# A change to a kernel

A Trainium2 kernel in raw Bass for eight cores. Each change is traced through the code before it is run; then its result is given, and at the end why.

## The inputs

From the reference program:

~~~python
kernel_name = 'mk_seq_preln_d1_jaxref_2048_43f538'
~~~

The reference program's inputs, by name, type and shape, before any split over the cores:

~~~text
L0_attn_x: float32 [4, 2048, 2048]
L0_attn_w_dq: float32 [2048, 768]
L0_attn_g_q: float32 [768]
L0_attn_w_uq: float32 [768, 3072]
L0_attn_w_dkv: float32 [2048, 512]
L0_attn_w_kr: float32 [2048, 64]
L0_attn_g_kv: float32 [512]
L0_attn_w_uk: float32 [512, 2048]
L0_attn_w_uv: float32 [512, 2048]
L0_attn_w_o: float32 [2048, 2048]
L0_ffn_wq_gate: int32 [5632, 2048]
L0_ffn_s_gate: float32 [5632]
L0_ffn_wq_up: int32 [5632, 2048]
L0_ffn_s_up: float32 [5632]
L0_ffn_wq_down: int32 [2048, 5632]
L0_ffn_s_down: float32 [2048]
~~~

## The kernel

This version passes the check below. Parts that the changes do not touch are left out, as marked.

~~~python
import math
import numpy as np
import ml_dtypes
import concourse.bass as bass
import concourse.mybir as mybir
from concourse.bass_utils import run_bass_kernel_spmd
F32 = mybir.dt.float32
BF16 = mybir.dt.bfloat16
I32 = mybir.dt.int32
AF = mybir.ActivationFunctionType
ALU = mybir.AluOpType
AX = mybir.AxisListType
S = 2048
DM = 2048
H = 16
NOPE = 128
RD = 64
VD = 128
QL = 768
KVL = 512
HID = 5632
NQ = 1024
NT = 16
SCALE = float(1.0 / math.sqrt(192.0))
LN_EPS = 1e-5
RMS_EPS = 1e-6
MAGIC = 8388608.0
NH = HID // 128
TOP = 229344
BASE = TOP - 200 * 1024
STG = 3
RING = 6
AHEAD = 4
UNITS = 24
NU = H * UNITS
KRING = 4
LOOK = 3
ROOT_BITS = float(0x1FBD1DF5)
C_HI = 6.28125
C_MID = float(np.float32(2 * np.pi - C_HI))
C_LO = float(np.float64(2 * np.pi) - np.float64(C_HI) - np.float64(np.float32(C_MID)))
INV2PI = float(1.0 / (2 * np.pi))
LOG1E4_32 = float(np.log(10000.0) / 32.0)
class Count:
    def __init__(self, nc, name, table):
        self.guard = nc.semaphore(name)
        self.h = self.guard.__enter__()
        self.name, self.table, self.n = name, table, 0
    def up(self, *key, by=1):
        self.n += by
        self.table[(self.name,) + key] = self.n
        return self.h, by
    def dma(self, *key):
        return self.up(*key, by=16)
    def also(self, *key):
        self.table[(self.name,) + key] = self.n
    def at(self, *key):
        return self.h, self.table.get((self.name,) + key, 1)
    def now(self):
        return self.h, self.n
class Alloc:
    def __init__(self, nc):
        self.nc = nc
        self.guards = {}
        self.order = {}
        self.k = 0
    def put(self, name, g):
        t = g.__enter__()
        self.guards[name] = g
        self.order[name] = self.k
        self.k += 1
        return t
    def sb(self, name, shape, dt, side=None):
        return self.put(name, self.nc.sbuf_tensor("%s__%d" % (name, self.k), shape, dt, side=side))
    def ps(self, name, shape, dt=F32):
        return self.put(name, self.nc.psum_tensor("%s__%d" % (name, self.k), shape, dt))
    def free(self, *names):
        for name in sorted(names, key=lambda n: -self.order[n]):
            self.guards.pop(name).__exit__(None, None, None)
            self.order.pop(name)
class Mem:
    pass
def dram(nc):
    d = Mem()
    def inp(name, shape, dt=F32):
        return nc.dram_tensor(name, shape, dt, kind="ExternalInput").ap()
    d.x_own = inp("x_own", [NQ, DM])
    d.x_oth = inp("x_oth", [NQ, DM])
    d.pos = inp("pos", [128, NT])
    d.second = inp("second", [128, 1])
    d.w_kvr = inp("w_kvr", [128, 16, KVL + RD])
    d.w_cq = inp("w_cq", [128, 16, QL])
    d.g_q_b = inp("g_q_b", [128, QL])
    d.g_kv_b = inp("g_kv_b", [128, KVL])
    d.w_uq_pe = inp("w_uq_pe", [128, 6, 1024])
    d.w_uq_no = inp("w_uq_no", [2, 128, 6, 1024])
    d.w_uk = inp("w_uk", [4, 128, 4, 512])
    d.w_uv = inp("w_uv", [128, 4, H * VD])
    d.w_o = inp("w_o", [H * VD, DM])
    d.wg = inp("wg", [NH, 128, DM], I32)
    d.s_gate_t = inp("s_gate_t", [128, NH])
    d.wu = inp("wu", [NH, 128, DM], I32)
    d.s_up_t = inp("s_up_t", [128, NH])
    d.wd = inp("wd", [4, 11, 128, 2048], I32)
    d.s_down_b = inp("s_down_b", [128, DM])
    d.y_out = nc.dram_tensor("y", [NQ, DM], F32, kind="ExternalOutput").ap()
    d.x1_scr = nc.dram_tensor("x1_scr", [NQ, DM], F32, kind="Internal").ap()
    return d
def memory(nc):
    al, m = Alloc(nc), Mem()
    m.al = al
    sb, ps = al.sb, al.ps
    def at(name, shape, dt, kb):
        return nc.alloc_sbuf_tensor_at(name, shape, dt, offset=BASE + int(kb * 1024))
    m.ones_mat = sb("ones_mat", [128, 128], BF16)
    m.iden = sb("iden", [128, 128], BF16)
    m.pick = sb("pick", [128, 143], BF16)
    m.mask = sb("mask", [128, 64], BF16)
    m.epsln = sb("epsln", [128, 1], F32)
    m.epsrms = sb("epsrms", [128, 1], F32)
    m.sgate_c = sb("sgate_c", [128, NH], F32)
    m.sup_c = sb("sup_c", [128, NH], F32)
    m.pos = sb("pos", [128, NT], F32)
    m.second = sb("second", [128, 1], F32)
    m.invf = sb("invf", [128, 32], F32)
    m.invfr = sb("invfr", [128, 32], F32)
    m.st = [sb("st%d" % i, [128, 32], F32) for i in range(3)]
    m.st2 = [sb("st2%d" % i, [128, 32], F32) for i in range(2)]
    m.rs = [sb("rs%d" % i, [128, 8], F32) for i in range(2)]
    m.qs = sb("qs", [128, 8, 16], BF16)
    m.qsf = sb("qsf", [128, 2, 16], F32)
    m.kmx = sb("kmx", [16, 32], F32)
    m.ra = sb("ra", [128, 4, 32], F32)
    m.bnd = sb("bnd", [16, NQ], BF16)
    m.kvn = [sb("kvn%d" % i, [128, KVL + RD], BF16) for i in range(2)]
    m.x = [at("x%d" % i, [128, DM], F32, 8 * i if i < 4 else 140 + 8 * (i - 4)) for i in range(6)]
    m.ta, m.tk, m.t1, m.t2 = [at("trig%d" % i, [128, NT, 32], F32, 32 + 2 * i) for i in range(4)]
    m.cqn = [at("cqn%d" % i, [128, QL], BF16, 156 + 1.5 * i) for i in range(2)]
    m.gq = at("gq", [128, QL], F32, 159)
    m.idif = at("idif", [128, 128], F32, 46)
    m.mdif = at("mdif", [128, 64], F32, 46.5)
    m.v = at("v", [128, H, 16, VD], BF16, 0)
    m.wo_sb = at("wo_sb", [128, 16, DM], BF16, 0)
    m.kvT = at("kvT", [128, 4, S], BF16, 64)
    m.kpe = at("kpe", [65, S], BF16, 80)
    m.cqT = at("cqT", [128, 6, NQ], BF16, 84)
    m.cos = at("cos", [128, NT, 32], F32, 96)
    m.sin = at("sin", [128, NT, 32], F32, 98)
    m.wcq = at("wcq", [128, 16, QL], BF16, 100)
    m.wq = [at("wq%d" % i, [128, 6, 1024], BF16, 100 + 12 * i) for i in range(3)]
    m.wuv = at("wuv", [128, 4, H * VD], BF16, 124)
    m.h = [at("h%d" % i, [128, DM], BF16, 164 + 4 * i) for i in range(2)]
    m.hT = [at("hT%d" % i, [128, 16, 128], BF16, 172 + 4 * i) for i in range(2)]
    m.gkv = at("gkv", [128, KVL], F32, 198)
    m.wkvr = at("wkvr", [128, 16, KVL + RD], BF16, 180)
    m.qa = at("qa", [128, 32, 32], F32, 152)
    m.qb = at("qb", [128, 32, 32], F32, 156)
    m.qr = [at("qr%d" % i, [128, H, 2, 32], BF16, 160 + 2 * i) for i in range(2)]
    m.qrs = [at("qrs%d" % i, [128, H, RD], BF16, 164 + 2 * i) for i in range(2)]
    m.qsq = [at("qsq%d" % i, [128, 512], BF16, 96 + 2 * i) for i in range(2)]
    m.q = at("q", [128, H, NQ], BF16, 136)
    m.qpe = at("qpe", [65, H, NQ], BF16, 168)
    m.kno = [at("kno%d" % i, [128, S], BF16, 84 + 4 * i) for i in range(KRING)]
    m.p = [at("p%d" % i, [128, 512], BF16, 108 + i) for i in range(4)]
    m.rec = [at("rec%d" % i, [128, 512], F32, 112 + 2 * i) for i in range(2)]
    m.ksq = at("ksq", [128, S], BF16, 116)
    m.kpe_sq = at("kpe_sq", [64, S], BF16, 120)
    m.wuk = [at("wuk%d" % i, [128, 4, 512], BF16, 100 + 4 * i) for i in range(2)]
    m.qn = at("qn", [16, NQ], F32, 132)
    m.x1t = [at("x1t%d" % i, [128, DM], F32, 64 + 8 * i) for i in range(2)]
    m.x1r = [at("x1r%d" % i, [128, 512], F32, 64 + 2 * i) for i in range(4)]
    m.y1 = [at("y1%d" % i, [128, 512], F32, 72 + 2 * i) for i in range(4)]
    m.h2 = [at("h2%d" % i, [128, DM], BF16, (80, 196)[i]) for i in range(2)]
    m.gate = [at("gate%d" % i, [128, NQ], BF16, 80 + 2 * i) for i in range(2)]
    m.h2T = at("h2T", [128, 16, NQ], BF16, 84)
    m.ring = [at("ring%d" % i, [128, 2048], BF16, 116 + 4 * i if i < 5 else 192) for i in range(RING)]
    m.act = [at("act%d" % i, [128, NQ], BF16, 2 * i if i < 32 else 136 + 2 * (i - 32)) for i in range(NH)]
    m.sdbc = at("sdbc", [128, DM], F32, 160)
    m.stg = [at("stg%d" % i, [128, 2048], I32, 168 + 8 * i) for i in range(STG)]
    m.ps_h = ps("ps_h", [128, 16, 128], BF16)
    m.ps_kv = ps("ps_kv", [128, 512])
    m.ps_v = [ps("ps_v%d" % i, [128, 512]) for i in range(2)]
    m.ps_cq = ps("ps_cq", [128, 1024])
    m.ps_t = ps("ps_t", [128, 8, 128], BF16)
    al.free("ps_t", "ps_cq", "ps_v1", "ps_v0", "ps_kv", "ps_h")
    m.ps_nq = ps("ps_nq", [128, 1024])
    m.ps_q = [ps("ps_q%d" % i, [128, 512]) for i in range(2)]
    m.ps_qp = ps("ps_qp", [128, 32, 32])
    m.ps_qt = ps("ps_qt", [64, 16, 128], BF16)
    al.free("ps_qt", "ps_qp")
    m.ps_q += [ps("ps_q%d" % i, [128, 512]) for i in (2, 3)]
    m.ps_k = [ps("ps_k%d" % i, [128, 512]) for i in range(2)]
    al.free("ps_k1", "ps_k0", "ps_q3", "ps_q2", "ps_q1", "ps_q0", "ps_nq")
    m.ps_s = [ps("ps_s%d" % i, [128, 512]) for i in range(3)]
    m.ps_cx = [ps("ps_cx%d" % i, [128, 512]) for i in range(2)]
    m.ps_sm = [ps("ps_sm%d" % i, [128, 512]) for i in range(2)]
    m.ps_f = ps("ps_f", [128, 512])
    al.free("ps_f", "ps_sm1", "ps_sm0", "ps_cx1", "ps_cx0", "ps_s2", "ps_s1", "ps_s0")
    m.ps_o = [ps("ps_o%d" % i, [128, 512]) for i in range(6)]
    m.ps_t2 = ps("ps_t2", [128, 16, 128], BF16)
    al.free("ps_t2", *["ps_o%d" % i for i in range(6)])
    m.ps_gate, m.ps_up = [], []
    for i in range(2):
        m.ps_gate.append(ps("ps_gate%d" % i, [128, 1024]))
        m.ps_up.append(ps("ps_up%d" % i, [128, 1024]))
    al.free("ps_gate0", "ps_gate1", "ps_up0", "ps_up1")
    m.ps_y = [ps("ps_y%d" % i, [128, 512]) for i in range(8)]
    return m
class Signals:
    def __init__(self, nc, table):
        self.every = []
        def c(name):
            self.every.append(Count(nc, name, table))
            return self.every[-1]
        self.pe, self.dve, self.act, self.pool = c("pe_done"), c("dve_done"), c("act_done"), c("pool_done")
        self.pos_in, self.gkv_in, self.small = c("pos_in"), c("gkv_in"), c("small_in")
        self.x_in = [c("x_in%d" % i) for i in range(6)]
        self.xr_in = [c("xr_in%d" % i) for i in range(2)]
        self.wkvr_in = [c("wkvr_in%d" % i) for i in range(4)]
        self.wcq_in = [c("wcq_in%d" % i) for i in range(4)]
        self.wuv_in = c("wuv_in")
        self.wq_in = [c("wq_in%d" % i) for i in range(3)]
        self.wuk_in = [c("wuk_in%d" % i) for i in range(2)]
        self.bound_in = c("bound_in")
        self.wo_in = [c("wo_in%d" % i) for i in range(16)]
        self.x1_out = [c("x1_out0"), c("x1_out1")]
        self.stg_in = [c("stg_in%d" % i) for i in range(STG)]
        self.s_down_in = c("s_down_in")
        self.x1_in = [c("x1_in%d" % i) for i in range(4)]
        self.y_out = [c("y_out%d" % i) for i in range(4)]
    def leave(self):
        for c in reversed(self.every):
            c.guard.__exit__(None, None, None)
def x_slot(n):
    return n % 4 if n < 8 else 4 + n % 2
def kv_bank(m, n):
    return m.ps_v[0] if n < 8 and n % 2 else m.ps_kv
def turned_count(s, n):
    return s.act if n < 8 else s.dve
def head_of(u):
    return u // UNITS
def slot_of(u):
    return 0 if u % UNITS < 8 else 1
def block_of(u):
    return u % UNITS if u % UNITS < 8 else u % UNITS - 8
def first_of(u):
    return u % UNITS in (0, 8)
def last_of(u):
    return u % UNITS in (7, UNITS - 1)
def pass_of(u):
    return 2 * head_of(u) + slot_of(u)
def is_masked(u):
    return slot_of(u) == 0 or block_of(u) >= 8
def start_of(u):
    return 64 * (block_of(u) % 8) if is_masked(u) else 0
def key_step(u):
    r = u % UNITS
    return r // 2 if head_of(u) < H - LOOK and r in (1, 3, 5, 7) else None
def norm_step(u):
    r = u % UNITS
    return (r - 10) // 2 if head_of(u) < H - LOOK and r in (10, 12, 14, 16) else None
def key_count(s, h, n):
    return s.act if n % 2 or h >= LOOK else s.dve
def sync_program(e, d, m, s):
    def rows(n):
        src = d.x_oth if n < 8 else d.x_own
        e.dma_start(out=m.x[x_slot(n)][:, :], in_=src[(n % 8) * 128:(n % 8 + 1) * 128, :]).then_inc(*s.x_in[x_slot(n)].dma(n))
    rows(0)
    e.dma_start(out=m.pos[:, :], in_=d.pos).then_inc(*s.pos_in.dma("positions"))
    rows(1)
    e.dma_start(out=m.gkv[:, :], in_=d.g_kv_b).then_inc(*s.gkv_in.dma("g kv"))
    for n in range(2, NT):
        if 4 <= n < 8:
            e.wait_ge(*s.act.at("h", n - 4))
        elif n >= 10:
            e.wait_ge(*s.act.at("h", n - 2))
        rows(n)
        if n == 5:
            for out_t, in_t in ((m.second[:, :], d.second), (m.gq[:, :], d.g_q_b),
                                (m.sgate_c[:, :], d.s_gate_t), (m.sup_c[:, :], d.s_up_t)):
                e.dma_start(out=out_t, in_=in_t).then_inc(*s.small.dma("constants"))
    for h in range(H):
        e.wait_ge(*s.dve.at("bound", h))
        e.dma_start(out=m.qpe[64:65, h, :], in_=m.bnd[h:h + 1, :]).then_inc(*s.bound_in.dma(h))
    sync_second(e, d, m, s)
def gpsimd_program(e, d, m, s):
    pool = s.pool
    e.iota(m.invfr[:, :], [[1, 32]], base=0, channel_multiplier=0,
           allow_small_or_imprecise_dtypes=True).then_inc(*pool.up("iota freq"))
    e.iota(m.idif[:, :], [[-1, 128]], base=0, channel_multiplier=1,
           allow_small_or_imprecise_dtypes=True).then_inc(*pool.up("iota identity"))
    e.iota(m.mdif[:, :], [[1, 64]], base=0, channel_multiplier=-1,
           allow_small_or_imprecise_dtypes=True).then_inc(*pool.up("iota mask"))
    for i in range(4):
        e.dma_start(out=m.wkvr[:, 4 * i:4 * i + 4, :], in_=d.w_kvr[:, 4 * i:4 * i + 4, :]).then_inc(*s.wkvr_in[i].dma("kvr"))
    e.wait_ge(*s.pe.at("kv", 0))
    for i in range(4):
        e.dma_start(out=m.wcq[:, 4 * i:4 * i + 4, :], in_=d.w_cq[:, 4 * i:4 * i + 4, :]).then_inc(*s.wcq_in[i].dma("cq"))
    e.wait_ge(*s.pe.at("kv", 5))
    e.dma_start(out=m.wuv[:, :, :], in_=d.w_uv).then_inc(*s.wuv_in.dma("uv"))
    e.wait_ge(*s.pe.at("projected", NT - 1))
    e.dma_start(out=m.wq[0][:, :, :], in_=d.w_uq_pe).then_inc(*s.wq_in[0].dma("pe"))
    e.dma_start(out=m.wq[1][:, :, :], in_=d.w_uq_no[0, :, :, :]).then_inc(*s.wq_in[1].dma("no", 0))
    e.wait_ge(*s.pe.at("v", 63))
    e.dma_start(out=m.wq[2][:, :, :], in_=d.w_uq_no[1, :, :, :]).then_inc(*s.wq_in[2].dma("no", 1))
    qa = m.qa[:, :, :].rearrange("p (h two) f -> p h two f", two=2)
    qb = m.qb[:, :, :].rearrange("p (h two) f -> p h two f", two=2)
    for t in range(8):
        b = t % 2
        e.wait_ge(*s.dve.at("q products", t))
        if t >= 2:
            e.wait_ge(*s.pe.at("q turned", t - 2))
            e.wait_ge(*s.act.at("q pe squares", t - 2))
        e.tensor_tensor(m.qr[b][:, :, 0, :], qa[:, :, 0, :], qb[:, :, 1, :], ALU.subtract).then_inc(*pool.up("q lower", t))
        e.tensor_tensor(m.qr[b][:, :, 1, :], qa[:, :, 1, :], qb[:, :, 0, :], ALU.add).then_inc(*pool.up("q rotated", t))
    e.wait_ge(*s.pe.at("q pe", 7))
    for g in range(2):
        e.dma_start(out=m.wuk[g][:, :, :], in_=d.w_uk[g, :, :, :]).then_inc(*s.wuk_in[g].dma(g))
    def key_squares(h, n):
        e.wait_ge(*key_count(s, h, n).at("k", h, n))
        if h:
            e.wait_ge(*s.pe.at("k norms", h - 1, n))
        sl = slice(n * 512, (n + 1) * 512)
        e.tensor_tensor(m.ksq[:, sl], m.kno[h % KRING][:, sl], m.kno[h % KRING][:, sl], ALU.mult).then_inc(*pool.up("k squares", h, n))
    for h in range(LOOK):
        for n in range(4):
            key_squares(h, n)
    for i in range(NU + 2):
        if i < NU and is_masked(i):
            a0 = start_of(i)
            e.wait_ge(*s.act.at("exp", i))
            e.tensor_tensor(m.p[i % 4][:, a0:a0 + 64], m.p[i % 4][:, a0:a0 + 64], m.mask[:, :], ALU.mult).then_inc(*pool.up("masked", i))
        if i >= 4 and key_step(i - 4) is not None:
            key_squares(head_of(i - 4) + LOOK, key_step(i - 4))
        if i >= 2 and (i - 2) % UNITS == 20:
            h = head_of(i - 2)
            if h:
                e.wait_ge(*s.pe.at("values", h * UNITS - 1))
                e.dma_start(out=m.wo_sb[:, h - 1, :], in_=d.w_o[(h - 1) * 128:h * 128, :]).then_inc(*s.wo_in[h - 1].dma("o"))
            if h in (3 - LOOK, 7 - LOOK):
                g = 2 if h == 3 - LOOK else 3
                e.wait_ge(*s.pe.at("k", 4 * g - 5, 3))
                e.dma_start(out=m.wuk[g % 2][:, :, :], in_=d.w_uk[g, :, :, :]).then_inc(*s.wuk_in[g % 2].dma(g))
    e.wait_ge(*s.pe.at("values", NU - 1))
    e.dma_start(out=m.wo_sb[:, H - 1, :], in_=d.w_o[(H - 1) * 128:H * 128, :]).then_inc(*s.wo_in[H - 1].dma("o"))
    gpsimd_second(e, d, m, s)
def tensor_program(t, d, m, s):
    pe = s.pe
    def turn(n):
        t.wait_ge(*s.act.at("h", n))
        if n == 0:
            t.wait_ge(*s.dve.at("identity"))
        else:
            t.wait_ge(*s.dve.at("hT", n - 1))
            t.wait_ge(*s.act.at("hT", n - 1))
        for c in range(16):
            i = t.transpose(m.ps_h[:, c, :], m.h[n % 2][:, c * 128:(c + 1) * 128], m.iden[:, :])
            if c in (7, 15):
                i.then_inc(*pe.up("turned", n, c // 8))
    def project_kv(n):
        t.wait_ge(*s.dve.at("hT", n))
        t.wait_ge(*s.act.at("hT", n))
        if n >= 2:
            t.wait_ge(*s.dve.at("kv", n - 2 if n < 9 else n - 1))
        for c in range(16):
            if n == 0 and c % 4 == 0:
                t.wait_ge(*s.wkvr_in[c // 4].at("kvr"))
            i = t.matmul(kv_bank(m, n)[:, :], m.hT[n % 2][:, c, :], m.wkvr[:, c, 0:KVL], start=(c == 0), stop=(c == 15))
        i.then_inc(*pe.up("kv", n))
    def project_rest(n):
        hT = m.hT[n % 2]
        if n:
            t.wait_ge(*s.dve.at("k rotated", n - 1))
        if n >= 8:
            if n > 8:
                t.wait_ge(*s.dve.at("cq", n - 1))
            for c in range(16):
                if n == 8 and c % 4 == 0:
                    t.wait_ge(*s.wcq_in[c // 4].at("cq"))
                t.matmul(m.ps_cq[:, 0:512], hT[:, c, :], m.wcq[:, c, 0:512], start=(c == 0), stop=(c == 15))
                t.matmul(m.ps_cq[:, 512:QL], hT[:, c, :], m.wcq[:, c, 512:QL], start=(c == 0), stop=(c == 15))
        for c in range(16):
            i = t.matmul(m.ps_cq[:, QL:QL + RD], hT[:, c, :], m.wkvr[:, c, KVL:KVL + RD], start=(c == 0), stop=(c == 15))
        i.then_inc(*pe.up("projected", n))
    def turn_kv(n):
        t.wait_ge(*s.dve.at("kv", n))
        t.wait_ge(*s.dve.at("k rotated", n))
        if n > 8:
            t.wait_ge(*s.dve.at("cqT", n - 1))
        elif n:
            t.wait_ge(*s.act.at("kvT", n - 1))
        for c in range(4):
            t.transpose(m.ps_t[:, c, :], m.kvn[n % 2][:, c * 128:(c + 1) * 128], m.iden[:, :])
        t.transpose(m.ps_t[0:64, 4, :], m.kvn[n % 2][:, KVL:KVL + RD], m.iden[:, :]).then_inc(*pe.up("kv turned", n))
    def turn_cq(n):
        t.wait_ge(*s.dve.at("cq", n))
        t.wait_ge(*s.dve.at("kvT", n))
        for c in range(6):
            i = t.transpose(m.ps_t[:, c, :], m.cqn[n % 2][:, c * 128:(c + 1) * 128], m.iden[:, :])
        i.then_inc(*pe.up("cq turned", n))
    def values(pair, part):
        t.wait_ge(*s.dve.at("kvT", 8 + pair))
        if pair == 0:
            t.wait_ge(*s.wuv_in.at("uv"))
        kc = 2 * pair + part
        for hg in range(4):
            n = kc * 4 + hg
            if n >= 2:
                t.wait_ge(*(s.act if n % 2 else s.dve).at("v", n - 2))
            for c in range(4):
                i = t.matmul(m.ps_v[n % 2][:, :], m.kvT[:, c, kc * 128:(kc + 1) * 128], m.wuv[:, c, hg * 512:(hg + 1) * 512],
                             start=(c == 0), stop=(c == 3))
            i.then_inc(*pe.up("v", n))
    turn(0)
    for n in range(8):
        turn(n + 1)
        project_kv(n)
        project_rest(n)
        if n:
            turn_kv(n - 1)
    for n in range(8, NT):
        if n + 1 < NT:
            turn(n + 1)
        turn_kv(n - 1)
        project_kv(n)
        if n >= 10:
            values(n - 10, 0)
        project_rest(n)
        if n > 8:
            turn_cq(n - 1)
        if n >= 10:
            values(n - 10, 1)
    turn_kv(NT - 1)
    values(6, 0)
    values(6, 1)
    turn_cq(NT - 1)
    values(7, 0)
    values(7, 1)
    def rotated_part(n):
        if n:
# ... lines 441 to 451 left out
    def turn_queries(n):
        t.wait_ge(*s.pool.at("q rotated", n))
        if n:
            t.wait_ge(*s.act.at("q pe", n - 1))
        rows = m.qr[n % 2][:, :, :, :].rearrange("p h two f -> p h (two f)")
        for h in range(H):
            i = t.transpose(m.ps_qt[:, h, :], rows[:, h, :], m.iden[:, :])
        i.then_inc(*pe.up("q turned", n))
# ... lines 460 to 480 left out
    def query_norms(h):
        for n in range(2):
            t.wait_ge(*s.act.at("q squares", h, n))
            t.matmul(m.ps_nq[:, n * 512:(n + 1) * 512], m.pick[:, 15 - h:143 - h], m.qsq[n][:, :],
                     start=(h == 0), stop=(h == H - 1)).then_inc(*pe.up("q norms", h, n))
# ... lines 486 to 495 left out
    def project_keys(h, n, out):
        g = h // 4
        if h % 4 == 0 and n == 0:
            t.wait_ge(*s.wuk_in[g % 2].at(g))
        for c in range(4):
            i = t.matmul(out, m.wuk[g % 2][:, c, (h % 4) * 128:(h % 4 + 1) * 128], m.kvT[:, c, n * 512:(n + 1) * 512],
                         start=(c == 0), stop=(c == 3))
        i.then_inc(*pe.up("k", h, n))
    def key_norms(h, n, out):
        t.wait_ge(*s.pool.at("k squares", h, n))
        t.wait_ge(*s.act.at("k pe squares"))
        sl = slice(n * 512, (n + 1) * 512)
        t.matmul(out, m.pick[:, 15 - h:143 - h], m.ksq[:, sl], start=True, stop=False)
        t.matmul(out, m.pick[0:64, 15 - h:143 - h], m.kpe_sq[:, sl], start=False, stop=True).then_inc(*pe.up("k norms", h, n))
    def first_keys(h):
        for n in range(4):
            j = 4 * h + n
            if j == 0:
                t.wait_ge(*s.act.at("q pe", 7))
            if j >= 2:
                t.wait_ge(*key_count(s, (j - 2) // 4, j % 2).at("k", (j - 2) // 4, (j - 2) % 4))
            project_keys(h, n, m.ps_k[j % 2][:, :])
    def first_norms(h):
        for n in range(4):
            if h:
                t.wait_ge(*s.dve.at("k max", h - 1, n))
            key_norms(h, n, m.ps_q[n][:, :])
# ... lines 523 to 530 left out
    first_norms(LOOK - 1)
    for i in range(NU + 2):
        if i < NU:
            h, sl, kc, a0 = head_of(i), slot_of(i), block_of(i), start_of(i)
            if i % UNITS == 0:
                t.wait_ge(*s.bound_in.at(h))
            if i >= 3:
# ... lines 538 to 542 left out
            t.matmul(m.ps_s[i % 3][:, a0:512], m.kpe[:, kc * 128:(kc + 1) * 128],
                     m.qpe[:, h, sl * 512 + a0:(sl + 1) * 512], start=False, stop=True).then_inc(*pe.up("scores", i))
        if i < 2:
            continue
# ... lines 547 to 566 left out
        t.matmul(m.ps_sm[b][:, a0:512], m.ones_mat[:, :], m.p[u % 4][:, a0:512], start=first_of(u),
                 stop=last_of(u)).then_inc(*pe.up("values", u))
    tensor_second(t, d, m, s)
def vector_program(v, d, m, s):
    dve = s.dve
    def after():
        v.wait_ge(*dve.now())
# ... lines 574 to 612 left out
    def turned_left(n):
        v.wait_ge(*s.pe.at("turned", n, 0))
        if n >= 2:
            v.wait_ge(*s.pe.at("projected", n - 2))
        v.tensor_copy(m.hT[n % 2][:, 0:8, :], m.ps_h[:, 0:8, :]).then_inc(*dve.up("hT", n))
    def kv_rows(n):
        rs = m.rs[n % 2]
        v.wait_ge(*s.act.at("kv dev", n))
        v.reciprocal(rs[:, 4:5], rs[:, 2:3]).then_inc(*dve.up("kv rdev", n))
        after()
        if n >= 2:
            v.wait_ge(*s.pe.at("kv turned", n - 2))
        v.scalar_tensor_tensor(m.kvn[n % 2][:, 0:KVL], kv_bank(m, n)[:, :], rs[:, 4:5], m.gkv[:, :],
                               ALU.mult, ALU.mult).then_inc(*dve.up("kv", n))
    def rotate_key(n):
        v.wait_ge(*(s.act.at("cq dev", n) if n >= 8 else s.pe.at("projected", n)))
        kr = m.ps_cq[:, QL:QL + RD].rearrange("p (two f) -> p two f", two=2)
        v.tensor_tensor(m.ra[:, 0:2, :], kr, m.cos[:, n, :].unsqueeze(1).to_broadcast([128, 2, 32]), ALU.mult).then_inc(*dve.up("k cos", n))
        v.tensor_tensor(m.ra[:, 2:4, :], kr, m.sin[:, n, :].unsqueeze(1).to_broadcast([128, 2, 32]), ALU.mult).then_inc(*dve.up("k sin", n))
        after()
        v.tensor_sub(m.kvn[n % 2][:, KVL:KVL + 32], m.ra[:, 0, :], m.ra[:, 3, :]).then_inc(*dve.up("k lower", n))
        v.tensor_add(m.kvn[n % 2][:, KVL + 32:KVL + 64], m.ra[:, 1, :], m.ra[:, 2, :]).then_inc(*dve.up("k rotated", n))
    def cq_rows(n):
        rs = m.rs[n % 2]
        v.reciprocal(rs[:, 5:6], rs[:, 3:4]).then_inc(*dve.up("cq rdev", n))
        after()
        if n >= 10:
            v.wait_ge(*s.pe.at("cq turned", n - 2))
        v.scalar_tensor_tensor(m.cqn[n % 2][:, :], m.ps_cq[:, 0:QL], rs[:, 5:6], m.gq[:, :],
                               ALU.mult, ALU.mult).then_inc(*dve.up("cq", n))
    def cq_columns(n):
        v.wait_ge(*s.pe.at("cq turned", n))
        v.tensor_copy(m.cqT[:, :, (n - 8) * 128:(n - 7) * 128], m.ps_t[:, 0:6, :]).then_inc(*dve.up("cqT", n))
    def value_rows(n):
        kc, hg = n // 4, n % 4
        v.wait_ge(*s.pe.at("v", n))
        v.tensor_copy(m.v[:, hg * 4:(hg + 1) * 4, kc, :], m.ps_v[0][:, :].rearrange("p (h f) -> p h f", h=4)).then_inc(*dve.up("v", n))
# ... lines 650 to 702 left out
    def query_sums(n):
        v.wait_ge(*s.act.at("q pe squares", n))
        v.reduce_sum(m.qsf[:, n % 2, :], m.qrs[n % 2][:, :, :], AX.X).then_inc(*dve.up("q pe sums of", n))
        after()
        v.tensor_copy(m.qs[:, n, :], m.qsf[:, n % 2, :]).then_inc(*dve.up("q pe sums", n))
    def query_rows(h):
        v.wait_ge(*s.pe.at("q", 2 * h))
        v.tensor_copy(m.q[:, h, 0:512], m.ps_q[0 if h < 8 else (2 * h) % 4][:, :]).then_inc(*dve.up("q", 2 * h))
# ... lines 711 to 724 left out
    def key_rows(h, n, ps):
        v.wait_ge(*s.pe.at("k", h, n))
        v.tensor_copy(m.kno[h % KRING][:, n * 512:(n + 1) * 512], ps).then_inc(*dve.up("k", h, n))
    def key_max(h, n, ps):
        v.wait_ge(*s.pe.at("k norms", h, n))
        v.reduce_max(m.kmx[:, n:n + 1], ps, AX.X).then_inc(*dve.up("k max", h, n))
# ... lines 731 to 746 left out
    def first_bound(h):
        for n in range(4):
            key_max(h, n, m.ps_q[n][0:16, :])
        bound(h)
# ... lines 751 to 756 left out
    def normalise(p):
        h, sl, b = p // 2, p % 2, p % 2
        v.wait_ge(*s.pe.at("values", h * UNITS + (UNITS - 1 if sl else 7)))
        v.reciprocal(m.rec[b][:, :], m.ps_sm[b][:, :]).then_inc(*dve.up("one over sum", p))
        after()
        v.scalar_tensor_tensor(m.q[:, h, sl * 512:(sl + 1) * 512], m.ps_cx[b][:, :], 1.0, m.rec[b][:, :],
                               ALU.mult, ALU.mult).then_inc(*dve.up("ctx", p))
    for u in range(NU):
        h = head_of(u)
        if last_of(u):
# ... lines 767 to 773 left out
def kv_columns(copy, e, m, s, count, n):
    off, c0 = (64, n * 256) if n < 8 else (0, (n - 8) * 256)
    e.wait_ge(*s.pe.at("kv turned", n))
    copy(m.kvT[:, :, c0:c0 + 256].rearrange("p c (b k) -> p c b k", b=2)[:, :, :, off:off + 64],
         m.ps_t[:, 0:4, :].rearrange("p c (b k) -> p c b k", b=2)).then_inc(*count.up("kvT rows", n))
    copy(m.kpe[0:64, c0:c0 + 256].rearrange("p (b k) -> p b k", b=2)[:, :, off:off + 64],
         m.ps_t[0:64, 4, :].rearrange("p (b k) -> p b k", b=2)).then_inc(*count.up("kvT", n))
def scalar_program(a, d, m, s):
    act = s.act
    def after():
        a.wait_ge(*act.now())
# ... lines 785 to 788 left out
    def deviation(n):
        st = m.st[n % 3]
        a.wait_ge(*s.dve.at("var", n))
        a.activation(st[:, 26:27], st[:, 25:26], AF.Sqrt, bias=m.epsln[:, 0:1]).then_inc(*act.up("dev", n))
    def normalise(n):
        st = m.st[n % 3]
        a.wait_ge(*s.dve.at("shift", n))
        if n >= 2:
            a.wait_ge(*s.pe.at("turned", n - 2, 1))
        a.activation(m.h[n % 2][:, :], m.x[x_slot(n)][:, :], AF.Identity, bias=st[:, 28:29], scale=st[:, 27:28]).then_inc(*act.up("h", n))
    def turned_right(n):
        a.wait_ge(*s.pe.at("turned", n, 1))
        if n >= 2:
            a.wait_ge(*s.pe.at("projected", n - 2))
        a.activation(m.hT[n % 2][:, 8:16, :], m.ps_h[:, 8:16, :], AF.Copy).then_inc(*act.up("hT", n))
    def copy(out, in_):
        return a.activation(out, in_, AF.Copy)
    def kv_root(n):
        rs = m.rs[n % 2]
        a.wait_ge(*s.pe.at("kv", n))
        if n >= 2:
            a.wait_ge(*s.pe.at("kv turned", n - 2))
        a.activation(m.kvn[n % 2][:, 0:KVL], kv_bank(m, n)[:, :], AF.Square, accum_out=rs[:, 0:1]).then_inc(*act.up("kv squares", n))
        after()
        a.activation(rs[:, 2:3], rs[:, 0:1], AF.Sqrt, scale=1.0 / KVL, bias=m.epsrms[:, 0:1]).then_inc(*act.up("kv dev", n))
    def cq_root(n):
        rs = m.rs[n % 2]
        a.wait_ge(*s.pe.at("projected", n))
        if n >= 10:
            a.wait_ge(*s.pe.at("cq turned", n - 2))
        a.activation(m.cqn[n % 2][:, :], m.ps_cq[:, 0:QL], AF.Square, accum_out=rs[:, 1:2]).then_inc(*act.up("cq squares", n))
        after()
        a.activation(rs[:, 3:4], rs[:, 1:2], AF.Sqrt, scale=1.0 / QL, bias=m.epsrms[:, 0:1]).then_inc(*act.up("cq dev", n))
    def value_rows(n):
        kc, hg = n // 4, n % 4
        a.wait_ge(*s.pe.at("v", n))
        a.activation(m.v[:, hg * 4:(hg + 1) * 4, kc, :], m.ps_v[1][:, :].rearrange("p (h f) -> p h f", h=4), AF.Copy).then_inc(*act.up("v", n))
# ... lines 826 to 830 left out
    a.wait_ge(*s.dve.at("sine squared"))
    a.activation(m.t2[:, :, :], m.t1[:, :, :], AF.Sqrt, bias=1.0, scale=-1.0).then_inc(*act.up("trig"))
    for n in range(8):
        turned_right(n + 1)
        deviation(n + 2)
        normalise(n + 2)
        kv_root(n)
        if n:
            kv_columns(copy, a, m, s, act, n - 1)
    kv_columns(copy, a, m, s, act, 7)
    for n in range(8, NT):
        if n + 1 < NT:
            turned_right(n + 1)
        if n + 2 < NT:
            deviation(n + 2)
        j = (n - 10) * 8
        if n >= 10:
            value_rows(j + 1)
        kv_root(n)
        if n >= 10:
            value_rows(j + 3)
        if n + 2 < NT:
            normalise(n + 2)
        cq_root(n)
        if n >= 10:
            value_rows(j + 5)
            value_rows(j + 7)
    for j in range(49, 64, 2):
        value_rows(j)
    def rotated_squares(n):
        a.wait_ge(*s.pool.at("q rotated", n))
        if n >= 2:
            a.wait_ge(*s.dve.at("q pe sums", n - 2))
        a.activation(m.qrs[n % 2][:, :, :], m.qr[n % 2][:, :, :, :].rearrange("p h two f -> p h (two f)"),
                     AF.Square).then_inc(*act.up("q pe squares", n))
    def rotated_columns(n):
        a.wait_ge(*s.pe.at("q turned", n))
        a.activation(m.qpe[0:64, :, n * 128:(n + 1) * 128], m.ps_qt[:, :, :], AF.Copy).then_inc(*act.up("q pe", n))
    def query_rows(h):
        a.wait_ge(*s.pe.at("q", 2 * h + 1))
        a.activation(m.q[:, h, 512:1024], m.ps_q[1 if h < 8 else (2 * h + 1) % 4][:, :], AF.Copy).then_inc(*act.up("q", 2 * h + 1))
        for n in (1, 0):
            if n:
                after()
            else:
                a.wait_ge(*s.dve.at("q", 2 * h))
            if h:
                a.wait_ge(*s.pe.at("q norms", h - 1, n))
            a.activation(m.qsq[n][:, :], m.q[:, h, n * 512:(n + 1) * 512], AF.Square).then_inc(*act.up("q squares", h, n))
    for n in range(8):
        if n:
            rotated_squares(n - 1)
        query_rows(n)
        if n:
            rotated_columns(n - 1)
    rotated_squares(7)
    rotated_columns(7)
    a.wait_ge(*s.dve.at("q pe sums", 7))
    for h in range(8, H):
        query_rows(h)
    def key_rows(h, n, ps):
        a.wait_ge(*s.pe.at("k", h, n))
        a.activation(m.kno[h % KRING][:, n * 512:(n + 1) * 512], ps, AF.Copy).then_inc(*act.up("k", h, n))
    for h in range(LOOK):
        for n in (1, 3):
            key_rows(h, n, m.ps_k[1][:, :])
        if h == 0:
            a.activation(m.kpe_sq[:, :], m.kpe[0:64, :], AF.Square).then_inc(*act.up("k pe squares"))
            a.wait_ge(*s.pe.at("q norms", H - 1, 1))
            a.activation(m.qn[:, :], m.ps_nq[0:16, :], AF.Sqrt).then_inc(*act.up("q length"))
    for i in range(NU + 2):
        if i < NU:
            a0 = start_of(i)
            a.wait_ge(*s.pe.at("scores", i))
            if i >= 4:
                a.wait_ge(*s.pe.at("values", i - 4))
            a.activation(m.p[i % 4][:, a0:512], m.ps_s[i % 3][:, a0:512], AF.Exp, scale=SCALE).then_inc(*act.up("exp", i))
        if i >= 2 and key_step(i - 2) is not None:
            key_rows(head_of(i - 2) + LOOK, key_step(i - 2), m.ps_f[:, :])
    scalar_second(a, d, m, s)
def ring_free(s, i):
    return s.pe.at("used", i - RING)
def sync_second(e, d, m, s):
    def weights(i):
        if i == 0:
            e.wait_ge(*s.pe.at("values", NU - 1))
        if i >= STG:
            e.wait_ge(*s.dve.at("cast", i - STG))
        if i < 2 * NH:
            src = (d.wg if i % 2 == 0 else d.wu)[i // 2, :, :]
        else:
            src = d.wd[(i - 2 * NH) // 11, (i - 2 * NH) % 11, :, :]
        e.dma_start(out=m.stg[i % STG][:, :], in_=src).then_inc(*s.stg_in[i % STG].dma(i))
    for tt in range(8):
        b = tt % 2
        if tt >= 2:
            e.wait_ge(*s.act.at("ln2 h", tt - 2))
            e.wait_ge(*s.x1_out[b].at(tt - 2))
        else:
            e.wait_ge(*s.pe.at("k", H - 1, 3))
        e.dma_start(out=m.x1t[b][:, :], in_=d.x_own[tt * 128:(tt + 1) * 128, :]).then_inc(*s.xr_in[b].dma("ln2", tt))
        if tt < AHEAD:
            weights(tt)
    for i in range(AHEAD, 2 * NH + 44):
        weights(i)
def gpsimd_second(e, d, m, s):
    for tt in range(8):
        e.wait_ge(*s.dve.at("x1", tt, 3))
        e.dma_start(out=d.x1_scr[tt * 128:(tt + 1) * 128, :], in_=m.x1t[tt % 2][:, :]).then_inc(*s.x1_out[tt % 2].dma(tt))
    e.wait_ge(*s.pe.at("o", 7, 3))
    e.dma_start(out=m.sdbc[:, :], in_=d.s_down_b).then_inc(*s.s_down_in.dma("s_down"))
    e.wait_ge(*s.x1_out[0].at(6))
    e.wait_ge(*s.x1_out[1].at(7))
    e.wait_ge(*s.act.at("ln2 h", 7))
    for ds in range(4):
        for tt in range(8):
            i = ds * 8 + tt
            b = i % 4
            if i >= 4:
                e.wait_ge(*s.dve.at("y", i - 4))
                e.dma_start(out=d.y_out[((i - 4) % 8) * 128:((i - 4) % 8 + 1) * 128, (i - 4) // 8 * 512:((i - 4) // 8 + 1) * 512],
                            in_=m.y1[b][:, :]).then_inc(*s.y_out[b].dma(i - 4))
            e.dma_start(out=m.x1r[b][:, :],
                        in_=d.x1_scr[tt * 128:(tt + 1) * 128, ds * 512:(ds + 1) * 512]).then_inc(*s.x1_in[b].dma(i))
    for i in range(28, 32):
        b = i % 4
        e.wait_ge(*s.dve.at("y", i))
        e.dma_start(out=d.y_out[(i % 8) * 128:(i % 8 + 1) * 128, 1536:2048], in_=m.y1[b][:, :]).then_inc(*s.y_out[b].dma(i))
    for i in range(28, 32):
        e.wait_ge(*s.y_out[i % 4].at(i))
def o_bank(tt, ds):
    return (tt * 4 + ds + 4) % 6
def tensor_second(t, d, m, s):
    pe = s.pe
    def turn(tt):
        t.wait_ge(*s.act.at("ln2 h", tt))
        if tt:
            t.wait_ge(*s.dve.at("h2T", tt - 1))
            t.wait_ge(*s.act.at("h2T", tt - 1))
        for c in range(16):
            i = t.transpose(m.ps_t2[:, c, :], m.h2[tt % 2][:, c * 128:(c + 1) * 128], m.iden[:, :])
            if c in (7, 15):
                i.then_inc(*pe.up("h2 turned", tt, c // 8))
    t.wait_ge(*s.dve.at("ctx", 2 * H - 1))
    for tt in range(8):
        for ds in range(4):
            n = tt * 4 + ds
            if n >= 6:
                t.wait_ge(*s.dve.at("x1", (n - 6) // 4, (n - 6) % 4))
            for c in range(16):
                if n == 0:
                    t.wait_ge(*s.wo_in[c].at("o"))
                i = t.matmul(m.ps_o[o_bank(tt, ds)][:, :], m.q[:, c:c + 1, tt * 128:(tt + 1) * 128],
                             m.wo_sb[:, c:c + 1, ds * 512:(ds + 1) * 512], start=(c == 0), stop=(c == 15))
            i.then_inc(*pe.up("o", tt, ds))
        if tt:
            turn(tt - 1)
    def gate_up(hc, which, nt):
        g = 2 * hc + which
        pp = (m.ps_up if which else m.ps_gate)[hc % 2]
        for c in range(16):
            i = t.matmul(pp[:, nt * 512:(nt + 1) * 512], m.ring[g % RING][:, c * 128:(c + 1) * 128],
                         m.h2T[:, c:c + 1, nt * 512:(nt + 1) * 512], start=(c == 0), stop=(c == 15))
        return i
    t.wait_ge(*s.dve.at("h2T", 3))
    t.wait_ge(*s.act.at("h2T", 3))
    t.wait_ge(*s.dve.at("x1", 7, 3))
    for which in range(2):
        t.wait_ge(*s.dve.at("cast", which))
        gate_up(0, which, 0)
    turn(7)
    t.wait_ge(*s.dve.at("h2T", 7))
    t.wait_ge(*s.act.at("h2T", 7))
    for hc in range(NH):
        for which in range(2):
            g = 2 * hc + which
            if hc:
                t.wait_ge(*s.dve.at("cast", g))
            if hc >= 2:
                t.wait_ge(*(s.dve.at("act", hc - 2) if which else s.act.at("silu", hc - 2)))
            for nt in range(1 if hc == 0 else 0, 2):
                i = gate_up(hc, which, nt)
            i.then_inc(*pe.up("gate up", hc, which))
            pe.also("used", g)
    for ds in range(4):
        g0 = 2 * NH + ds * 11
        def part(s0, s1, tt):
            for sec in range(s0, s1):
                for j in range(4):
                    hc = sec * 4 + j
                    i = t.matmul(m.ps_y[tt][:, :], m.act[hc][:, tt * 128:(tt + 1) * 128],
                                 m.ring[(g0 + sec) % RING][:, j * 512:(j + 1) * 512], start=(hc == 0), stop=(hc == NH - 1))
            return i
        t.wait_ge(*s.dve.at("cast", g0))
        t.wait_ge(*s.dve.at("cast", g0 + 1))
        for tt in range(8):
            if ds:
                t.wait_ge(*s.dve.at("y", (ds - 1) * 8 + tt))
            elif tt == 0:
                t.wait_ge(*s.dve.at("act", NH - 2))
            elif tt == 4:
                t.wait_ge(*s.dve.at("act", NH - 1))
            i = part(0, 2, tt)
        i.then_inc(*pe.up("used", g0))
        pe.also("used", g0 + 1)
        for sec in range(2, 9):
            t.wait_ge(*s.dve.at("cast", g0 + sec))
            for j in range(4):
                hc = sec * 4 + j
                for tt in range(8):
                    i = t.matmul(m.ps_y[tt][:, :], m.act[hc][:, tt * 128:(tt + 1) * 128],
                                 m.ring[(g0 + sec) % RING][:, j * 512:(j + 1) * 512], start=False, stop=False)
            i.then_inc(*pe.up("used", g0 + sec))
        t.wait_ge(*s.dve.at("cast", g0 + 9))
        t.wait_ge(*s.dve.at("cast", g0 + 10))
        for tt in range(8):
            part(9, 11, tt).then_inc(*pe.up("y", ds * 8 + tt))
        pe.also("used", g0 + 9)
        pe.also("used", g0 + 10)
def vector_second(v, d, m, s):
    dve = s.dve
    def cast(i):
        v.wait_ge(*s.stg_in[i % STG].at(i))
        if i >= RING:
            v.wait_ge(*ring_free(s, i))
        v.tensor_scalar(m.ring[i % RING][:, :], m.stg[i % STG][:, :], -128.0, None, ALU.add).then_inc(*dve.up("cast", i))
    for tt in range(8):
        b = tt % 2
        st = m.st2[b]
        for ds in range(4):
            v.wait_ge(*s.pe.at("o", tt, ds))
            if ds == 0:
                v.wait_ge(*s.xr_in[b].at("ln2", tt))
            xp = m.x1t[b][:, ds * 512:(ds + 1) * 512]
            v.tensor_add(xp, m.ps_o[o_bank(tt, ds)][:, :], xp).then_inc(*dve.up("x1", tt, ds))
            v.wait_ge(*dve.now())
            v.bn_stats(st[:, ds * 6:(ds + 1) * 6], xp).then_inc(*dve.up("x1 stats", tt, ds))
        v.wait_ge(*dve.now())
        v.bn_aggr(st[:, 24:26], st[:, 0:24]).then_inc(*dve.up("ln2 var", tt))
        if tt:
            h2t_left(v, m, s, tt - 1)
        if tt < AHEAD:
            cast(tt)
        v.wait_ge(*s.act.at("ln2 dev", tt))
        v.reciprocal(st[:, 27:28], st[:, 26:27]).then_inc(*dve.up("ln2 rdev", tt))
        v.wait_ge(*dve.now())
        v.tensor_scalar(st[:, 28:29], st[:, 24:25], st[:, 27:28], -1.0, ALU.mult, ALU.mult).then_inc(*dve.up("ln2 shift", tt))
    h2t_left(v, m, s, 7)
    for hc in range(NH):
        for g in (2 * hc + AHEAD, 2 * hc + AHEAD + 1):
            cast(g)
        v.wait_ge(*s.pe.at("gate up", hc, 1))
        v.wait_ge(*s.act.at("silu", hc))
        v.scalar_tensor_tensor(m.act[hc][:, :], m.ps_up[hc % 2][:, :], m.sup_c[:, hc:hc + 1], m.gate[hc % 2][:, :],
                               ALU.mult, ALU.mult).then_inc(*dve.up("act", hc))
    v.wait_ge(*s.s_down_in.at("s_down"))
    for ds in range(4):
        for sec in range(11):
            i = 2 * NH + ds * 11 + sec + AHEAD
            if i < 2 * NH + 44:
                cast(i)
        for tt in range(8):
            i = ds * 8 + tt
            b = i % 4
            v.wait_ge(*s.pe.at("y", i))
            if i >= 4:
                v.wait_ge(*s.y_out[b].at(i - 4))
            v.tensor_mul(m.y1[b][:, :], m.ps_y[tt][:, :], m.sdbc[:, ds * 512:(ds + 1) * 512]).then_inc(*dve.up("scaled", i))
            v.wait_ge(*s.x1_in[b].at(i))
            v.wait_ge(*dve.now())
            v.tensor_add(m.y1[b][:, :], m.y1[b][:, :], m.x1r[b][:, :]).then_inc(*dve.up("y", i))
def h2t_left(v, m, s, tt):
    v.wait_ge(*s.pe.at("h2 turned", tt, 0))
    v.tensor_copy(m.h2T[:, 0:8, tt * 128:(tt + 1) * 128], m.ps_t2[:, 0:8, :]).then_inc(*s.dve.up("h2T", tt))
def scalar_second(a, d, m, s):
    act = s.act
    def h2t_right(tt):
        a.wait_ge(*s.pe.at("h2 turned", tt, 1))
        a.activation(m.h2T[:, 8:16, tt * 128:(tt + 1) * 128], m.ps_t2[:, 8:16, :], AF.Copy).then_inc(*act.up("h2T", tt))
    for tt in range(8):
        b = tt % 2
        st = m.st2[b]
        a.wait_ge(*s.dve.at("ln2 var", tt))
        a.activation(st[:, 26:27], st[:, 25:26], AF.Sqrt, bias=m.epsln[:, 0:1]).then_inc(*act.up("ln2 dev", tt))
        a.wait_ge(*s.dve.at("ln2 shift", tt))
        if tt >= 2:
            a.wait_ge(*s.pe.at("h2 turned", tt - 2, 1))
        a.activation(m.h2[b][:, :], m.x1t[b][:, :], AF.Identity, bias=st[:, 28:29],
                     scale=st[:, 27:28]).then_inc(*act.up("ln2 h", tt))
        if tt:
            h2t_right(tt - 1)
    h2t_right(7)
    for hc in range(NH):
        a.wait_ge(*s.pe.at("gate up", hc, 0))
        if hc >= 2:
            a.wait_ge(*s.dve.at("act", hc - 2))
        a.activation(m.gate[hc % 2][:, :], m.ps_gate[hc % 2][:, :], AF.Silu,
                     scale=m.sgate_c[:, hc:hc + 1]).then_inc(*act.up("silu", hc))
def lay_out(table):
    nc = bass.Bass("TRN2", target_bir_lowering=False)
    d, m, s = dram(nc), memory(nc), Signals(nc, table)
    with nc.Block() as block:
        block.sync(lambda e: sync_program(e, d, m, s))
        block.tensor(lambda e: tensor_program(e, d, m, s))
        block.vector(lambda e: vector_program(e, d, m, s))
        block.scalar(lambda e: scalar_program(e, d, m, s))
        block.gpsimd(lambda e: gpsimd_program(e, d, m, s))
    s.leave()
    return nc
def build_nc():
    table = {}
    lay_out(table)
    return lay_out(table)
def up_tiles(w):
    w = np.asarray(w, dtype=np.int32).reshape(NH, 128, 16, 128)
    return np.ascontiguousarray(w.transpose(0, 3, 2, 1)).reshape(NH, 128, DM)
def down_tiles(w):
    w = np.asarray(w, dtype=np.int32).reshape(4, 512, 11, 4, 128)
    return np.ascontiguousarray(w.transpose(0, 2, 4, 3, 1)).reshape(4, 11, 128, 2048)
_cache = {}
def kernel(**inputs):
    f = lambda k: np.ascontiguousarray(np.asarray(inputs[k], dtype=np.float32))
    rows_of = lambda k, c: np.ascontiguousarray(k.reshape(c, 128, -1).transpose(1, 0, 2))
    wide = lambda k: np.ascontiguousarray(np.broadcast_to(f(k).reshape(1, -1), (128, f(k).size)))
    x = f("L0_attn_x")
    w_uq = f("L0_attn_w_uq").reshape(QL, H, NOPE + RD)
    w_kr = f("L0_attn_w_kr")
    w = {
        "w_kvr": rows_of(np.concatenate([f("L0_attn_w_dkv"), w_kr], axis=1), 16),
        "w_cq": rows_of(f("L0_attn_w_dq"), 16),
        "w_uq_pe": rows_of(np.ascontiguousarray(w_uq[:, :, NOPE:]).reshape(QL, H * RD), 6),
        "w_uq_no": np.stack([rows_of(np.ascontiguousarray(w_uq[:, i * 8:(i + 1) * 8, :NOPE]).reshape(QL, 1024), 6) for i in range(2)]),
        "w_uk": np.stack([rows_of(f("L0_attn_w_uk")[:, i * 512:(i + 1) * 512], 4) for i in range(4)]),
        "w_uv": rows_of(f("L0_attn_w_uv"), 4),
        "w_o": f("L0_attn_w_o"),
        "g_q_b": wide("L0_attn_g_q"),
        "g_kv_b": wide("L0_attn_g_kv"),
# ... lines 1168 to 1180 left out
    for core in range(8):
# ... lines 1182 to 1190 left out
    res = run_bass_kernel_spmd(nc, in_maps, core_ids=list(range(8)))
    y = np.empty((4, S, DM), dtype=np.float32)
    for core in range(8):
        b, rows = sels[core]
# ... lines 1195 to 1197 left out
~~~

## The check

Each version is built for the chip and then run in the instruction-level simulator with its race detector on. The run must end, and the outputs must be finite and agree with the reference within bounds. A version can fail by a data race, a semaphore race, a deadlock, NaN or inf, wrong values, a read of memory that it has not written, or a refusal by the build. The simulator fills memory that was never written with NaN and refuses most reads of bytes that still belong to an earlier tile. The race detector takes semaphore waits and drains, with what follows from them, as order. Queue order serves between TensorE's matmuls and transposes, except in the row-tile case below; on another engine it does not order a compute instruction's write after an earlier compute instruction's read, whatever the distance. It also counts as data races, when nothing orders them, two engines on one PSUM bank and 32-partition quadrant, reads included; two matmuls from different row tiles of one tiling mode into one bank and quadrant; and two Pool instructions in which different Q7 cores both read or both write the same 16 partitions, the cores being counted from each operand's start partition. A wait on an engine's compute instruction covers its earlier compute instructions. Most reads of SBUF or PSUM bytes last written under another tensor's name are refused, padding included.

## Change 1, to the kernel above

~~~diff
--- before.py
+++ after.py
@@ -140,7 +140,8 @@
     m.idif = at("idif", [128, 128], F32, 46)
     m.mdif = at("mdif", [128, 64], F32, 46.5)
     m.v = at("v", [128, H, 16, VD], BF16, 0)
-    m.wo_sb = at("wo_sb", [128, 16, DM], BF16, 0)
+    m.wo_sb = at("wo_sb", [128, 14, DM], BF16, 0)
+    m.wo_last = at("wo_last", [128, 2, DM], BF16, 184)
     m.kvT = at("kvT", [128, 4, S], BF16, 64)
     m.kpe = at("kpe", [65, S], BF16, 80)
     m.cqT = at("cqT", [128, 6, NQ], BF16, 84)
@@ -334,15 +335,17 @@
             key_squares(head_of(i - 4) + LOOK, key_step(i - 4))
         if i >= 2 and (i - 2) % UNITS == 20:
             h = head_of(i - 2)
-            if h:
+            if 0 < h < 15:
                 e.wait_ge(*s.pe.at("values", h * UNITS - 1))
                 e.dma_start(out=m.wo_sb[:, h - 1, :], in_=d.w_o[(h - 1) * 128:h * 128, :]).then_inc(*s.wo_in[h - 1].dma("o"))
             if h in (3 - LOOK, 7 - LOOK):
                 g = 2 if h == 3 - LOOK else 3
                 e.wait_ge(*s.pe.at("k", 4 * g - 5, 3))
                 e.dma_start(out=m.wuk[g % 2][:, :, :], in_=d.w_uk[g, :, :, :]).then_inc(*s.wuk_in[g % 2].dma(g))
-    e.wait_ge(*s.pe.at("values", NU - 1))
-    e.dma_start(out=m.wo_sb[:, H - 1, :], in_=d.w_o[(H - 1) * 128:H * 128, :]).then_inc(*s.wo_in[H - 1].dma("o"))
+            if h == 13:
+                e.wait_ge(*s.pe.at("scores", 12 * UNITS - 1))
+                for r in (14, 15):
+                    e.dma_start(out=m.wo_last[:, r - 14, :], in_=d.w_o[r * 128:(r + 1) * 128, :]).then_inc(*s.wo_in[r].dma("o"))
     gpsimd_second(e, d, m, s)
 def tensor_program(t, d, m, s):
     pe = s.pe
@@ -914,6 +917,8 @@
     def weights(i):
         if i == 0:
             e.wait_ge(*s.pe.at("values", NU - 1))
+        if i == STG - 1:
+            e.wait_ge(*s.pe.at("o", 7, 3))
         if i >= STG:
             e.wait_ge(*s.dve.at("cast", i - STG))
         if i < 2 * NH:
@@ -929,9 +934,9 @@
         else:
             e.wait_ge(*s.pe.at("k", H - 1, 3))
         e.dma_start(out=m.x1t[b][:, :], in_=d.x_own[tt * 128:(tt + 1) * 128, :]).then_inc(*s.xr_in[b].dma("ln2", tt))
-        if tt < AHEAD:
+        if tt < STG - 1:
             weights(tt)
-    for i in range(AHEAD, 2 * NH + 44):
+    for i in range(STG - 1, 2 * NH + 44):
         weights(i)
 def gpsimd_second(e, d, m, s):
     for tt in range(8):
@@ -958,6 +963,8 @@
         e.dma_start(out=d.y_out[(i % 8) * 128:(i % 8 + 1) * 128, 1536:2048], in_=m.y1[b][:, :]).then_inc(*s.y_out[b].dma(i))
     for i in range(28, 32):
         e.wait_ge(*s.y_out[i % 4].at(i))
+def o_rows(m, c):
+    return m.wo_sb[:, c, :] if c < 14 else m.wo_last[:, c - 14, :]
 def o_bank(tt, ds):
     return (tt * 4 + ds + 4) % 6
 def tensor_second(t, d, m, s):
@@ -981,7 +988,7 @@
                 if n == 0:
                     t.wait_ge(*s.wo_in[c].at("o"))
                 i = t.matmul(m.ps_o[o_bank(tt, ds)][:, :], m.q[:, c:c + 1, tt * 128:(tt + 1) * 128],
-                             m.wo_sb[:, c:c + 1, ds * 512:(ds + 1) * 512], start=(c == 0), stop=(c == 15))
+                             o_rows(m, c)[:, ds * 512:(ds + 1) * 512], start=(c == 0), stop=(c == 15))
             i.then_inc(*pe.up("o", tt, ds))
         if tt:
             turn(tt - 1)
@@ -1069,13 +1076,15 @@
         v.bn_aggr(st[:, 24:26], st[:, 0:24]).then_inc(*dve.up("ln2 var", tt))
         if tt:
             h2t_left(v, m, s, tt - 1)
-        if tt < AHEAD:
+        if tt < STG - 1:
             cast(tt)
         v.wait_ge(*s.act.at("ln2 dev", tt))
         v.reciprocal(st[:, 27:28], st[:, 26:27]).then_inc(*dve.up("ln2 rdev", tt))
         v.wait_ge(*dve.now())
         v.tensor_scalar(st[:, 28:29], st[:, 24:25], st[:, 27:28], -1.0, ALU.mult, ALU.mult).then_inc(*dve.up("ln2 shift", tt))
     h2t_left(v, m, s, 7)
+    for i in range(STG - 1, AHEAD):
+        cast(i)
     for hc in range(NH):
         for g in (2 * hc + AHEAD, 2 * hc + AHEAD + 1):
             cast(g)
~~~

### Trace

1. The diff, in order.
 - `memory`: `wo_sb` shrinks to 14 rows (0 to 56 KB); new `wo_last` [128, 2, 2048] BF16 at 184 KB, 8 KB, up to 192.
 - Pool loop: the `w_o` load runs for `0 < h < 15`. The final load and its `values`, NU-1 wait go. At `h == 13`, after `scores` 12*24-1, rows 14 and 15 go to `wo_last` on `wo_in[14]`, `wo_in[15]`.
 - `weights`: `i == STG - 1` waits `o`, 7, 3.
 - Sync: the loop over `tt` issues weights 0 and 1 only; 2 onward follow it.
 - `o_rows` is added; the output projection's moving operand uses it.
 - DVE: casts 0 and 1 stay in the loop over `tt`; casts 2 and 3 move behind `h2t_left(7)`.

2. Row coverage. The branch runs at (i-2) % 24 == 20, so h is 0 to 15, once each. h=1 loads row 0, h=7 row 6, h=14 row 13 into `wo_sb[:, 13, :]`, the last valid index of 14. At h=13 the inner loop writes `wo_last[:, 0, :]` and `[:, 1, :]`. Each `wo_in[r]` gets one +16, and PE at n == 0 waits `wo_in[c].at("o")` = 16 for c = 0 to 15. `o_rows` maps c=14 to index 0 and c=15 to index 1. All sixteen rows are present once, and indices agree.

3. Who else owns 184 to 192 KB? `qpe` is 168 to 200, 2 KB per head: heads 8 to 11 lie exactly there. `wkvr` is 180 to 198. `stg[2]` is 184 to 192. `ring[5]` is 192 to 196, `h2[1]` 196 to 200, `stg[1]` ends at 184, `hT` ends at 180. So `qpe` heads 8 to 11, `wkvr` and `stg[2]` are the neighbours to settle.

4. Does the new DMA overwrite `qpe` before its last reader? Head 11's last unit is 11*24+23 = 287 = 12*24-1, and the score matmul over `m.qpe[:, h, ...]` carries `pe.up("scores", i)`. The Pool wait is on `scores` 287, whose increment sits on that matmul, and a wait on it covers earlier PE instructions. Heads 12 to 15 lie at 192 to 200, untouched. Closed for readers.

5. Are earlier writers of those bytes ordered too? ACT writes `qpe[0:64]` in `rotated_columns`; PE waits `act` "q pe", 7 before the first keys, long before scores. The bound row of head h is written by a sync DMA, and PE waits `s.bound_in.at(h)` at i % 24 == 0, so for h = 11 before unit 264. `wkvr` is read by PE matmuls of `project_rest(15)`, earlier in PE order than any score. Part of `bound` is left out, but it signals through the printed `s.dve.at("bound", h)`. Every older access reaches Pool through that PE wait.

6. Can that Pool wait hang? h=13 comes at i = 2+13*24+20 = 334. Unit 334 has r=22, block 14, masked, so Pool has already waited `exp` 334, which needs `scores` 334. The wait for 287 is met on arrival.

7. Does anything write 184 to 192 between the load and the projection? The only candidate is `stg[2]`, by weights 2, 5, 8 and so on. `if i == STG - 1` is i=2, and weights 2 waits `o`, 7, 3, the last projection matmul (tt=7, ds=3, c=15 reads `wo_last[1]`). All `wo_last` reads come before it in PE order, and PE had waited for both loads. Later uses of the slot follow on the sync queue behind that wait and each waits `cast(i-3)`. WAR and WAW both have semaphores.

8. Removed Pool wait on `values` NU-1: what did it cover? After it, `gpsimd_second` first waits `dve` "x1", tt, 3, which needs `o`, which needs all contexts. `sdbc` waits `o`, 7, 3; the `x1r` loads wait `x1_out` and `ln2 h` 7. Nothing there leaned on it. v heads 14 and 15 (56 to 64 KB) are now untouched until `act[28]` to `act[31]` are written by DVE after "gate up" waits, which follow every `values` on PE.

9. Deadlock in the weight stream? Sync: x1t loads 0 to 7, with weights 0 and 1, then weights 2 waits `o`, 7, 3. Projection matmuls wait for `ctx`, `x1` and `wo_in`, and the turns between them for `ln2 h` and `h2T`, none of them for a cast; of the casts, DVE's loop over `tt` needs 0 and 1 only, fed by weights 0 and 1. PE then waits `cast` 0, 1 for `gate_up(0, which, 0)`, runs `turn(7)`, then waits `h2T` 7. DVE runs `h2t_left(7)` before `cast(2)`, so PE gets its halves (ACT's as well). `cast(2)` waits `stg_in[2]`, given by weights 2; `cast(3)` waits weights 3, which waits `cast(0)`. PE wants `cast` 2 first at hc=1. DVE at hc=0 does casts 4 and 5, needing weights 4 (`cast` 1) and 5 (`cast` 2). `cast(6)` needs `used` 0, given at hc=0. No cycle.

10. Did moving casts 2 and 3 open a gap on DVE? In trips 2 and 3 `cast(tt)` stood ahead of `v.wait_ge(*s.act.at("ln2 dev", tt))`, and that wait remains before the reciprocal. The bn chain keeps its `dve.now()` waits. Counts come from the table of the first layout pass, so the changed DVE numbering is carried to every waiter. `ring[2]` (124 to 128) and `ring[3]` are written after DMAs issued behind `o`, 7, 3, so old readers of those bytes are long done. Each `stg_in` semaphore still has one DMA in flight.

11. Operand legality. `o_rows(m, c)[:, ds*512:(ds+1)*512]` slices an access pattern, as `rows[:, h, :]` in `turn_queries` also does. The result is [128, 512] BF16, one output bank, with stationary `m.q[:, c:c+1, ...]` of [128, 1, 128]. Moving operand max is 128×512 in the Trainium skill's TensorE text, so it fits. A 3-D operand beside a 2-D one also occurs in `gate_up`. The load converts fp32 to BF16 and stays on the Pool queue, where the skill's DMA text says a casting DMA must be issued.

12. Name test: `wo_last` is fully written, 128 partitions by both rows, under its own name before the first read at c=14; `stg[2]` is written whole by its DMA before `cast(2)`. No stale or unwritten bytes are read.

13. Weighing. No fault stands. The riskiest new access is the `wo_last` load over `qpe` heads 8 to 11 and its later overwrite by `stg[2]`; the first is closed by `e.wait_ge(*s.pe.at("scores", 12 * UNITS - 1))`, the second by the `o`, 7, 3 wait in `weights`. The remaining doubt is in left-out lines of `bound` and the builder's view of mixed operand ranks. The forecast is a pass.

Verdict before the run: it passes the check (chance of passing: 91 in 100).

### Result

The version passed the check. It also gave the right result on a Trainium2 chip.

## Why change 1 passed

A near version failed with a data race:

~~~text
RaceCondition: Single-core race (core 0)
WRITE(h2T_116) without proper synchronization with prior op READ(wo_last_60) which is PE instruction #3943, but this WRITE is only synchronized with PE instructions through #3928.
Prior Instruction I-5910 :  PE Matmult out=[dt.float32@ps_o0__49_set:[[512, 128], [1, 512]]] in=[dt.bfloat16@wo_last_60_set:[[4096, 128], [1, 512]], dt.bfloat16@q_85_set+14592:[[16384, 128], [1, 128]]] start_tensor_calc=False stop_tensor_calc=False tile_size=(128, 128) tile_position=(0, 0) 
[cut]
~~~

From that version to this one:

~~~diff
--- before.py
+++ after.py
@@ -142,5 +142,5 @@
     m.v = at("v", [128, H, 16, VD], BF16, 0)
     m.wo_sb = at("wo_sb", [128, 14, DM], BF16, 0)
-    m.wo_last = at("wo_last", [128, 2, DM], BF16, 100)
+    m.wo_last = at("wo_last", [128, 2, DM], BF16, 184)
     m.kvT = at("kvT", [128, 4, S], BF16, 64)
     m.kpe = at("kpe", [65, S], BF16, 80)
@@ -344,5 +344,5 @@
                 e.dma_start(out=m.wuk[g % 2][:, :, :], in_=d.w_uk[g, :, :, :]).then_inc(*s.wuk_in[g % 2].dma(g))
             if h == 13:
-                e.wait_ge(*s.pe.at("k", H - 1, 3))
+                e.wait_ge(*s.pe.at("scores", 12 * UNITS - 1))
                 for r in (14, 15):
                     e.dma_start(out=m.wo_last[:, r - 14, :], in_=d.w_o[r * 128:(r + 1) * 128, :]).then_inc(*s.wo_in[r].dma("o"))
@@ -918,4 +918,6 @@
         if i == 0:
             e.wait_ge(*s.pe.at("values", NU - 1))
+        if i == STG - 1:
+            e.wait_ge(*s.pe.at("o", 7, 3))
         if i >= STG:
             e.wait_ge(*s.dve.at("cast", i - STG))
@@ -933,7 +935,7 @@
             e.wait_ge(*s.pe.at("k", H - 1, 3))
         e.dma_start(out=m.x1t[b][:, :], in_=d.x_own[tt * 128:(tt + 1) * 128, :]).then_inc(*s.xr_in[b].dma("ln2", tt))
-        if tt < AHEAD:
+        if tt < STG - 1:
             weights(tt)
-    for i in range(AHEAD, 2 * NH + 44):
+    for i in range(STG - 1, 2 * NH + 44):
         weights(i)
 def gpsimd_second(e, d, m, s):
@@ -1075,5 +1077,5 @@
         if tt:
             h2t_left(v, m, s, tt - 1)
-        if tt < AHEAD:
+        if tt < STG - 1:
             cast(tt)
         v.wait_ge(*s.act.at("ln2 dev", tt))
@@ -1082,4 +1084,6 @@
         v.tensor_scalar(st[:, 28:29], st[:, 24:25], st[:, 27:28], -1.0, ALU.mult, ALU.mult).then_inc(*dve.up("ln2 shift", tt))
     h2t_left(v, m, s, 7)
+    for i in range(STG - 1, AHEAD):
+        cast(i)
     for hc in range(NH):
         for g in (2 * hc + AHEAD, 2 * hc + AHEAD + 1):
~~~

The risk is where `wo_last` lives while the c = 14 and c = 15 matmuls of every projection group, up to `o`, 7, 3, still read it. In the near version it lay at 100, so at 100 to 108 KB. `h2T` spans 84 to 116 KB at 2 KB per chunk, so those bytes are chunks 8 to 11, which `h2t_right` writes on ACT (the message cuts off the writer, but `h2t_left` on DVE writes only chunks 0 to 7).

The message fits exactly. The `q` offset 14592 is 14*1024 + 2*128: c = 14, tt = 2. Bank `ps_o0` and `wo_last` offset 0 give ds = 0. That matmul is the 15th after `turn(0)`, and #3943 - #3928 = 15. So the write waited only for `pe.at("h2 turned", 0, 1)`, while the tt = 2 matmul came later.

At 184 the next tenant is `stg[2]` (184 to 192 KB), whose first DMA is weights 2. Under `if i == STG - 1:` it waits `s.pe.at("o", 7, 3)`, the increment on the last projection matmul, whose earlier PE reads that wait covers. Address 184 without that wait is not run. The deciding rule, from the section on the check, is that a write needs a wait or an explicit drain, with what follows from them, covering another engine's earlier read.

The trace in hindsight. The forecast was right. Step 7 decided it: it names `stg[2]` as the later writer of 184 to 192 KB and closes it with the `o`, 7, 3 wait, the kind of later-tenant hazard on which the near version failed. Step 4 closes the other side, the reads of `qpe` heads 8 to 11, through `scores` 287. Step 5 leaned partly on the left-out lines of `bound`, though the wait `s.bound_in.at(h)` it used is printed. The result settles step 13's two doubts, `bound` and operands of mixed rank, for this version: it passed the check and gave the right result on the chip.

To carry over. When a buffer is moved onto bytes of other fixed-address tensors, list the tenants before and after it, and check that the first write by the later tenant waits for the buffer's last read, not merely for some earlier instruction on the reading engine.
